# First version: hand-synchronised pre-LN attention and binarised FFN layer, software-pipelined over batches, with overlaid SBUF buffers and float32r hi/lo matmuls

A Trainium2 kernel in raw Bass, reviewed for correctness before it was run.

## The reference

~~~python
import numpy as np
import jax
import jax.numpy as jnp
def _softmax(x, axis=-1):
    return jax.nn.softmax(x, axis=axis)
def _gelu(x):
    return jax.nn.gelu(x, approximate=True)
def _silu(x):
    return jax.nn.silu(x)
def _sigmoid(x):
    return jax.nn.sigmoid(x)
def _layernorm(x, axis=-1, eps=1e-05):
    m = jnp.mean(x, axis=axis, keepdims=True)
    v = jnp.var(x, axis=axis, keepdims=True)
    return (x - m) / jnp.sqrt(v + eps)
def _scatter_add(tgt, idx, src, axis=0):
    return tgt.at[idx].add(src)
def _segment_sum(src, seg, n):
    return jax.ops.segment_sum(src, seg, n)
kernel_name = 'mk_seq_preln_d1_jaxref_r4_927b5d'
def setup_inputs(seed: int=0):
    np.random.seed(seed)
    _w = jnp.asarray
    def _L0_attn_setup():
        import jax, jax.numpy as jnp
        import numpy as np
        B, S, D = (4, 512, 256)
        def _gaussian_mask(seq_len, dtype):
            pos = jnp.arange(seq_len, dtype=dtype)
            center = seq_len / 2
            sigma = seq_len / 4
            m = jnp.exp(-0.5 * ((pos - center) / sigma) ** 2)
            return m[None, None, :]
        key = jax.random.key(seed)
        ks = jax.random.split(key, 9)
        sc = 1.0 / np.sqrt(D)
        return {'x': jax.random.normal(ks[0], (B, S, D), dtype=jnp.float32), 'Wq': jax.random.normal(ks[1], (D, D), dtype=jnp.float32) * sc, 'bq': jnp.zeros((D,), dtype=jnp.float32), 'Wk': jax.random.normal(ks[2], (D, D), dtype=jnp.float32) * sc, 'bk': jnp.zeros((D,), dtype=jnp.float32), 'Wv': jax.random.normal(ks[3], (D, D), dtype=jnp.float32) * sc, 'bv': jnp.zeros((D,), dtype=jnp.float32), 'Wo': jax.random.normal(ks[4], (D, D), dtype=jnp.float32) * sc, 'bo': jnp.zeros((D,), dtype=jnp.float32)}
    _L0_attn_in = _L0_attn_setup()
    def _L0_ffn_setup():
        import jax, jax.numpy as jnp
        import numpy as np
        def _binarize(w):
            alpha = jax.lax.stop_gradient(jnp.mean(jnp.abs(w), axis=1, keepdims=True))
            bw = alpha * jnp.sign(w)
            return w + jax.lax.stop_gradient(bw - w)
        key = jax.random.key(seed)
        k1, k2, k3, k4, k5 = jax.random.split(key, 5)
        D, H = (256, 1024)
        x = jax.random.normal(k1, (64, 196, D), dtype=jnp.float32)
        w1 = jax.random.normal(k2, (H, D), dtype=jnp.float32) * 0.02
        b1 = jax.random.normal(k3, (H,), dtype=jnp.float32) * 0.02
        w2 = jax.random.normal(k4, (D, H), dtype=jnp.float32) * 0.02
        b2 = jax.random.normal(k5, (D,), dtype=jnp.float32) * 0.02
        return {'x': x, 'w1': w1, 'b1': b1, 'w2': w2, 'b2': b2}
    _L0_ffn_in = _L0_ffn_setup()
    _d = {'L0_attn_x': _L0_attn_in['x'], 'L0_attn_Wq': _L0_attn_in['Wq'], 'L0_attn_bq': _L0_attn_in['bq'], 'L0_attn_Wk': _L0_attn_in['Wk'], 'L0_attn_bk': _L0_attn_in['bk'], 'L0_attn_Wv': _L0_attn_in['Wv'], 'L0_attn_bv': _L0_attn_in['bv'], 'L0_attn_Wo': _L0_attn_in['Wo'], 'L0_attn_bo': _L0_attn_in['bo'], 'L0_ffn_w1': _L0_ffn_in['w1'], 'L0_ffn_b1': _L0_ffn_in['b1'], 'L0_ffn_w2': _L0_ffn_in['w2'], 'L0_ffn_b2': _L0_ffn_in['b2']}
    _x0 = _d['L0_attn_x']
    _d['L0_attn_x'] = jax.random.normal(jax.random.fold_in(jax.random.key(seed), 1), (16, 1024, 256), dtype=_x0.dtype)
    del _x0
    return _d
def reference(L0_attn_x, L0_attn_Wq, L0_attn_bq, L0_attn_Wk, L0_attn_bk, L0_attn_Wv, L0_attn_bv, L0_attn_Wo, L0_attn_bo, L0_ffn_w1, L0_ffn_b1, L0_ffn_w2, L0_ffn_b2):
    def _L0_attn_ref(x, Wq, bq, Wk, bk, Wv, bv, Wo, bo):
        import jax, jax.numpy as jnp
        import numpy as np
        B, S, D = (4, 512, 256)
        def _gaussian_mask(seq_len, dtype):
            pos = jnp.arange(seq_len, dtype=dtype)
            center = seq_len / 2
            sigma = seq_len / 4
            m = jnp.exp(-0.5 * ((pos - center) / sigma) ** 2)
            return m[None, None, :]
        d = x.shape[-1]
        Q = x @ Wq.T + bq
        K = x @ Wk.T + bk
        V = x @ Wv.T + bv
        scores = jnp.einsum('bqd,bkd->bqk', Q, K) / jnp.sqrt(jnp.asarray(d, x.dtype))
        scores = scores * _gaussian_mask(x.shape[1], x.dtype)
        attn = jax.nn.softmax(scores, axis=-1)
        out = jnp.einsum('bqk,bkd->bqd', attn, V)
        return out @ Wo.T + bo
    def _L0_ffn_ref(x, w1, b1, w2, b2):
        import jax, jax.numpy as jnp
        import numpy as np
        def _binarize(w):
            alpha = jax.lax.stop_gradient(jnp.mean(jnp.abs(w), axis=1, keepdims=True))
            bw = alpha * jnp.sign(w)
            return w + jax.lax.stop_gradient(bw - w)
        bw1 = _binarize(w1)
        h = jnp.einsum('bsd,hd->bsh', x, bw1) + b1
        h = jax.nn.gelu(h, approximate=False)
        bw2 = _binarize(w2)
        out = jnp.einsum('bsh,dh->bsd', h, bw2) + b2
        return out
    x = L0_attn_x
    x = x + _L0_attn_ref(_layernorm(x, axis=-1), L0_attn_Wq, L0_attn_bq, L0_attn_Wk, L0_attn_bk, L0_attn_Wv, L0_attn_bv, L0_attn_Wo, L0_attn_bo)
    x = x + _L0_ffn_ref(_layernorm(x, axis=-1), L0_ffn_w1, L0_ffn_b1, L0_ffn_w2, L0_ffn_b2)
    return x
_drawn_inputs = setup_inputs
def setup_inputs(seed=0):
    import zlib
    import numpy as np
    out = dict(_drawn_inputs(seed))
    spreads = {'L0_attn_bq': (0.0, 0.8),
     'L0_attn_bk': (0.0, 2.0),
     'L0_attn_bv': (0.0, 0.1),
     'L0_attn_bo': (0.0, 0.1)}
    factors = {'L0_ffn_b1': 8.0, 'L0_ffn_b2': 2.948}
    for name, (base, spread) in spreads.items():
        noise = np.random.default_rng([zlib.crc32(name.encode()), seed]).standard_normal(out[name].shape)
        drawn = base * np.exp(spread * noise) if base else spread * noise
        out[name] = jnp.asarray(drawn.astype(out[name].dtype))
    for name, factor in factors.items():
        out[name] = (out[name] * factor).astype(out[name].dtype)
    return out
~~~

## The kernel

A first version; none has passed the check yet.

The kernel runs a pre-layernorm attention block and a sign-binarised FFN for 16 batches of 1024×256 in one raw program with per-engine streams and explicit semaphores. Wq/Wk and Wv/Wo are folded into `M` and `N` once. The key bias is folded in through `x+1`, and large products use float32r high and low parts to keep near-fp32 accuracy. While batch b finishes attention and its FFN, the rows, queries, keys and values of batch b+1 are prepared in PSUM banks that have become free. Buffers that are not live together share SBUF addresses, so the whole working set fits.

~~~python
from contextlib import ExitStack
import numpy as np
import concourse.bass as bass
from concourse import mybir
F32 = mybir.dt.float32
F32R = mybir.dt.float32r
ACT = mybir.ActivationFunctionType
ALU = mybir.AluOpType
AX_X = mybir.AxisListType.X
P = 128
HALF = 512
EPS = 1e-5
def gaussian_mask_row(seq, tiles):
    pos = np.arange(seq, dtype=np.float32)
    mask = np.exp(np.float32(-0.5) * ((pos - np.float32(seq / 2)) / np.float32(seq / 4)) ** 2)
    return np.ascontiguousarray(mask.astype(np.float32).reshape(P, tiles).T).reshape(-1)
def preln_attention_ffn(nc, x, Wq, bq, Wk, bk, Wv, bv, Wo, bo, w1, b1, w2, b2, mask, out):
    B, S, D = x.shape
    H = w1.shape[0]
    T = S // P
    C = D // P
    J = H // P
    N2 = S // HALF
    TH = T // N2
    PAIRS = B // 2
    QG = C * N2
    VG = T // 2
    SCALE = float(D) ** -0.5
    x_v = x.rearrange("b (p t) d -> b p t d", t=T)
    out_v = out.rearrange("b (p t) d -> b p t d", t=T)
    with ExitStack() as ctx:
        def sb(name, shape, dt=F32, stack=ctx):
            return stack.enter_context(nc.sbuf_tensor(name, shape, dt))
        def sem(name):
            return ctx.enter_context(nc.semaphore(name))
        ident = sb("ident", [P, P])
        ones = sb("ones", [P, P])
        mask_bc = sb("mask_bc", [P, S])
        bias_bc = sb("bias_bc", [P, D])
        b2_bc = sb("b2_bc", [P, D])
        alpha2_bc = sb("alpha2_bc", [P, D])
        alpha1 = sb("alpha1", [P, J])
        alpha2 = sb("alpha2", [P, C])
        cols = sb("cols", [P, J + 3 * C])
        ccol = sb("ccol", [P, C])
        wkt = sb("wkt", [P, C])
        Mh = sb("Mh", [P, C, D], F32R)
        Ml = sb("Ml", [P, C, D], F32R)
        Nh = sb("Nh", [P, C, D], F32R)
        Nl = sb("Nl", [P, C, D], F32R)
        sgn1 = sb("sgn1", [P, C, H], F32R)
        sgn2 = sb("sgn2", [P, J, D], F32R)
        xin = [sb(f"xin{s}", [P, T, D]) for s in range(2)]
        kh = sb("kh", [P, C, S], F32R)
        kl = sb("kl", [P, C, S], F32R)
        qh = sb("qh", [P, C, S], F32R)
        ql = sb("ql", [P, C, S], F32R)
        vh = sb("vh", [P, T, D], F32R)
        vl = sb("vl", [P, T, D], F32R)
        g = sb("g", [P, 2, S])
        ys = sb("ys", [P, 2, D])
        mhalf = sb("mhalf", [P, T])
        eps = sb("eps", [P, T])
        st1 = sb("st1", [P, T, 6])
        mv1 = sb("mv1", [P, T, 2])
        ve1 = sb("ve1", [P, T])
        rstd1 = sb("rstd1", [P, T])
        st2 = sb("st2", [P, T, 6])
        mv2 = sb("mv2", [P, T, 2])
        ve2 = sb("ve2", [P, T])
        rstd2 = sb("rstd2", [P, T])
        nmax = sb("nmax", [P, T])
        rsum = sb("rsum", [P, T])
        rinv = sb("rinv", [P, T])
        with ExitStack() as place:
            xn1 = sb("xn1", [P, T, D], F32, place)
            xn2 = sb("xn2", [P, T, D], F32, place)
        with ExitStack() as place:
            x2h = sb("x2h", [P, C, S], F32R, place)
            x2l = sb("x2l", [P, C, S], F32R, place)
            with ExitStack() as inner:
                xh = sb("xh", [P, C, S], F32R, inner)
                xl = sb("xl", [P, C, S], F32R, inner)
                kmf = sb("kmf", [P, C, S], F32, inner)
                prob = sb("prob", [P, 2, S], F32, inner)
                pth = sb("pth", [P, 2, S], F32R, inner)
                ptl = sb("ptl", [P, 2, S], F32R, inner)
            with ExitStack() as inner:
                sb("gap", [P, 3 * C * S], F32, inner)
                wq = sb("wq", [P, C, D], F32, inner)
                wk = sb("wk", [P, C, D], F32, inner)
                wv = sb("wv", [P, C, D], F32, inner)
                wo = sb("wo", [P, C, D], F32, inner)
                wkc = sb("wkc", [P, C, D], F32, inner)
                woT = sb("woT", [P, C, D], F32, inner)
                w1s = sb("w1s", [P, J, D], F32, inner)
                w2s = sb("w2s", [P, C, H], F32, inner)
                neg = sb("neg", [P, J, D], F32, inner)
                rows = sb("rows", [J + 3 * C, P], F32, inner)
                bvb = sb("bvb", [P, C, P], F32, inner)
                diag = sb("diag", [P, C, P], F32, inner)
            gh = sb("gh", [P, J, S], F32R, place)
            gl = sb("gl", [P, J, S], F32R, place)
        ps = ctx.enter_context(nc.psum_tensor("ps", [P, 8, HALF], F32))
        PT_BANK, OUT_BANK = 4, 6
        x_loaded = [sem(f"x_loaded{s}") for s in range(2)]
        wqk_loaded, wvo_loaded, wff_loaded, small_loaded = (
            sem(n) for n in ("wqk_loaded", "wvo_loaded", "wff_loaded", "small_loaded"))
        consts_set, cols_turned, prep_pe, prep_dve, prep_act = (
            sem(n) for n in ("consts_set", "cols_turned", "prep_pe", "prep_dve", "prep_act"))
        y_stored = sem("y_stored")
        stats1, aggr1, vareps1, rstd1_set, xn1_set, xbias_added = (
            sem(n) for n in ("stats1", "aggr1", "vareps1", "rstd1_set", "xn1_set", "xbias_added"))
        x_turned, xh_set, xl_set, km_set, kh_set, kl_set = (
            sem(n) for n in ("x_turned", "xh_set", "xl_set", "km_set", "kh_set", "kl_set"))
        q_summed, qh_set, ql_set, v_summed, vh_set, vl_set = (
            sem(n) for n in ("q_summed", "qh_set", "ql_set", "v_summed", "vh_set", "vl_set"))
        scored, max_set, exp_set, p_turned, pth_set, ptl_set, rinv_set, pv_summed, x1_set = (
            sem(n) for n in ("scored", "max_set", "exp_set", "p_turned", "pth_set", "ptl_set", "rinv_set",
                             "pv_summed", "x1_set"))
        stats2, aggr2, vareps2, rstd2_set, xn2_set, b2_added = (
            sem(n) for n in ("stats2", "aggr2", "vareps2", "rstd2_set", "xn2_set", "b2_added"))
        x2_turned, x2h_set, x2l_set, hidden, gelu_set, gh_set, gl_set = (
            sem(n) for n in ("x2_turned", "x2h_set", "x2l_set", "hidden", "gelu_set", "gh_set", "gl_set"))
        ffn_summed, ffn_scaled, y_set = (sem(n) for n in ("ffn_summed", "ffn_scaled", "y_set"))
        block = ctx.enter_context(nc.Block())
        def slot(s):
            return ps[:, 2 * s:2 * s + 2, :]
        def two(ap):
            return ap.rearrange("p (a n) -> p a n", a=2)
        def half(n):
            return slice(n * HALF, (n + 1) * HALF)
        def tile(t):
            return slice(t * P, (t + 1) * P)
        @block.sync
        def _(sp):
            sp.dma_start(xin[0][:], x_v[0]).then_inc(x_loaded[0], 16)
            sp.dma_start(w1s[:], w1.rearrange("(j p) d -> p j d", p=P)).then_inc(wff_loaded, 16)
            sp.dma_start(w2s[:], w2.rearrange("(c p) h -> p c h", p=P)).then_inc(wff_loaded, 16)
            sp.dma_start(xin[1][:], x_v[1]).then_inc(x_loaded[1], 16)
            def store_and_load(i, s, more):
                b = 2 * i + s
                for n in range(N2):
                    sp.wait_ge(y_set, T * b + TH * (n + 1))
                    sp.dma_start(out_v[b, :, n * TH:(n + 1) * TH, :],
                                 xin[s][:, n * TH:(n + 1) * TH, :]).then_inc(y_stored, 16)
                if more:
                    sp.wait_ge(y_stored, 16 * N2 * (b + 1))
                    sp.dma_start(xin[s][:], x_v[b + 2]).then_inc(x_loaded[s], 16)
            with sp.Fori(0, PAIRS - 1) as i:
                store_and_load(i, 0, True)
                store_and_load(i, 1, True)
            store_and_load(PAIRS - 1, 0, False)
            store_and_load(PAIRS - 1, 1, False)
            sp.wait_ge(y_stored, 16 * N2 * B)
        @block.gpsimd
        def _(pool):
            pool.memset(ident[:], 0.0).then_inc(consts_set, 1)
            pool.memset(ones[:], 1.0).then_inc(consts_set, 1)
            pool.memset(mhalf[:], -0.5).then_inc(consts_set, 1)
            pool.memset(eps[:], EPS).then_inc(consts_set, 1)
            pool.wait_ge(consts_set, 4)
            pool.affine_select(out=ident[:], in_=ident[:], compare_op=ALU.not_equal, fill=1.0, base=0,
                               pattern=[[-1, P]], channel_multiplier=1).then_inc(consts_set, 1)
            def rstd_attention(b):
                pool.wait_ge(aggr1, T * (b + 1))
                pool.tensor_tensor(ve1[:], mv1[:, :, 1], eps[:], ALU.add).then_inc(vareps1, 1)
                pool.wait_ge(vareps1, b + 1)
                pool.tensor_tensor(rstd1[:], ve1[:], mhalf[:], ALU.pow).then_inc(rstd1_set, 1)
            def rstd_ffn(b, q):
                pool.wait_ge(aggr2, T * b + q + 1)
                pool.tensor_tensor(ve2[:, q:q + 1], mv2[:, q, 1:2], eps[:, q:q + 1], ALU.add).then_inc(vareps2, 1)
                pool.wait_ge(vareps2, T * b + q + 1)
                pool.tensor_tensor(rstd2[:, q:q + 1], ve2[:, q:q + 1], mhalf[:, q:q + 1],
                                   ALU.pow).then_inc(rstd2_set, 1)
            def split_keys(b):
                for n in range(N2):
                    pool.wait_ge(kh_set, N2 * b + n + 1)
                    pool.tensor_tensor(kl[:, :, half(n)], kmf[:, :, half(n)],
                                       kh[:, :, half(n)].bitcast(F32), ALU.subtract).then_inc(kl_set, 1)
            def add_bias(b, s, t):
                if t == 0:
                    pool.wait_ge(xn1_set, T * (b + 1))
                pool.tensor_tensor(xin[s][:, t, :], xin[s][:, t, :], bias_bc[:], ALU.add).then_inc(xbias_added, 1)
            rstd_attention(0)
            split_keys(0)
            pool.wait_ge(prep_dve, 10)
            for t in range(T):
                add_bias(0, 0, t)
            def batch(i, s, more):
                b = 2 * i + s
                for q in range(TH):
                    rstd_ffn(b, q)
                if more:
                    rstd_attention(b + 1)
                for q in range(TH, T):
                    rstd_ffn(b, q)
                if more:
                    split_keys(b + 1)
                for j in range(J):
                    if j == 0:
                        pool.wait_ge(xn2_set, T * (b + 1))
                    pool.wait_ge(gelu_set, J * b + j + 1)
                    pool.tensor_tensor(xin[s][:, j, :], xin[s][:, j, :], b2_bc[:], ALU.add).then_inc(b2_added, 1)
                    pool.tensor_copy(gh[:, j, :], g[:, j % 2, :]).then_inc(gh_set, 1)
                for t in range(T):
                    if t == 0:
                        pool.wait_ge(b2_added, T * (b + 1))
                    pool.wait_ge(ffn_scaled, T * b + t + 1)
                    pool.tensor_tensor(xin[s][:, t, :], xin[s][:, t, :], ys[:, t % 2, :], ALU.add).then_inc(y_set, 1)
                    if more:
                        add_bias(b + 1, 1 - s, t)
            with pool.Fori(0, PAIRS - 1) as i:
                batch(i, 0, True)
                batch(i, 1, True)
            batch(PAIRS - 1, 0, True)
            batch(PAIRS - 1, 1, False)
        @block.scalar
        def _(act):
            act.dma_start(wq[:], Wq.rearrange("(c p) d -> p c d", p=P)).then_inc(wqk_loaded, 16)
            act.dma_start(wk[:], Wk.rearrange("(c p) d -> p c d", p=P)).then_inc(wqk_loaded, 16)
            act.dma_start(wv[:], Wv.rearrange("(c p) d -> p c d", p=P)).then_inc(wvo_loaded, 16)
            act.dma_start(wo[:], Wo.rearrange("(c p) d -> p c d", p=P)).then_inc(wvo_loaded, 16)
            act.dma_start(rows[0:J, :], b1.rearrange("(j p) -> j p", p=P)).then_inc(small_loaded, 16)
            for n, b_dram in enumerate((bq, bk, bv)):
                act.dma_start(rows[J + C * n:J + C * (n + 1), :],
                              b_dram.rearrange("(c p) -> c p", p=P)).then_inc(small_loaded, 16)
            act.dma_start(mask_bc[:], mask.partition_broadcast(P)).then_inc(small_loaded, 16)
            act.dma_start(bias_bc[:], bo.partition_broadcast(P)).then_inc(small_loaded, 16)
            act.dma_start(b2_bc[:], b2.partition_broadcast(P)).then_inc(small_loaded, 16)
            act.wait_ge(prep_pe, 1)
            act.activation(Mh[:].rearrange("p c d -> p (c d)"), ps[:, 0, :], ACT.Copy, scale=SCALE).then_inc(prep_act, 1)
            act.wait_ge(prep_pe, 4)
            act.activation(Nh[:].rearrange("p c d -> p (c d)"), ps[:, 3, :], ACT.Copy).then_inc(prep_act, 1)
            def hi_rows(b, n):
                act.wait_ge(x_turned, N2 * b + n + 1)
                act.activation(xh[:, :, half(n)], slot(n), ACT.Copy).then_inc(xh_set, 1)
            def hi_queries(b):
                for k in range(QG):
                    n, m = divmod(k, C)
                    act.wait_ge(q_summed, QG * b + k + 1)
                    act.activation(qh[:, m, half(n)], ps[:, PT_BANK + k, :], ACT.Identity,
                                   bias=ccol[:, m:m + 1]).then_inc(qh_set, 1)
            def hi_values(b):
                for k in range(VG):
                    act.wait_ge(v_summed, VG * b + k + 1)
                    act.activation(vh[:, 2 * k:2 * k + 2, :], two(ps[:, PT_BANK + k, :]), ACT.Copy).then_inc(vh_set, 1)
            def hi_keys(b):
                for n in range(N2):
                    act.wait_ge(km_set, N2 * b + n + 1)
                    act.activation(kh[:, :, half(n)], kmf[:, :, half(n)], ACT.Copy).then_inc(kh_set, 1)
            act.wait_ge(prep_dve, 5)
            for n in range(N2):
                hi_rows(0, n)
            hi_queries(0)
            hi_keys(0)
            hi_values(0)
            def exponentials(b, q):
                act.wait_ge(max_set, T * b + q + 1)
                if q == 0:
                    act.wait_ge(ffn_summed, T * b)
                act.activation(two(prob[:, q % 2, :]), slot(q % 2), ACT.Exp, bias=nmax[:, q:q + 1],
                               accum_out=rsum[:, q:q + 1]).then_inc(exp_set, 1)
            def hi_probs(b, q):
                act.wait_ge(p_turned, T * b + q + 1)
                act.activation(two(pth[:, q % 2, :]), ps[:, PT_BANK:PT_BANK + 2, :], ACT.Copy).then_inc(pth_set, 1)
            def batch(i, s, more):
                b = 2 * i + s
                exponentials(b, 0)
                for q in range(T - 1):
                    hi_probs(b, q)
                    exponentials(b, q + 1)
                if more:
                    hi_rows(b + 1, 0)
                hi_probs(b, T - 1)
                if more:
                    hi_rows(b + 1, 1)
                    hi_queries(b + 1)
                    hi_keys(b + 1)
                for n in range(N2):
                    act.wait_ge(x2_turned, N2 * b + n + 1)
                    act.activation(x2h[:, :, half(n)], slot(n), ACT.Copy).then_inc(x2h_set, 1)
                if more:
                    hi_values(b + 1)
                for j in range(J):
                    act.wait_ge(hidden, J * b + j + 1)
                    if j >= 2:
                        act.wait_ge(gl_set, J * b + j - 1)
                    act.activation(two(g[:, j % 2, :]), slot(1 + j % 2), ACT.Gelu, bias=cols[:, j:j + 1],
                                   scale=alpha1[:, j:j + 1]).then_inc(gelu_set, 1)
            with act.Fori(0, PAIRS - 1) as i:
                batch(i, 0, True)
                batch(i, 1, True)
            batch(PAIRS - 1, 0, True)
            batch(PAIRS - 1, 1, False)
        @block.vector
        def _(dve):
            def stats_attention(b, s, loads, tiles):
                for t in tiles:
                    if t == 0:
                        dve.wait_ge(x_loaded[s], 16 * loads)
                    dve.bn_stats(st1[:, t, :], xin[s][:, t, :]).then_inc(stats1, 1)
            def aggregate_attention(b):
                for t in range(T):
                    dve.bn_aggr(mv1[:, t, :], st1[:, t, :]).then_inc(aggr1, 1)
            def normalize_attention(b, s, tiles):
                for t in tiles:
                    if t == 0:
                        dve.wait_ge(rstd1_set, b + 1)
                    dve.tensor_scalar(xn1[:, t, :], xin[s][:, t, :], mv1[:, t, 0:1], rstd1[:, t:t + 1],
                                      ALU.subtract, ALU.mult).then_inc(xn1_set, 1)
            def lo_rows(b, n):
                dve.wait_ge(xh_set, N2 * b + n + 1)
                dve.tensor_tensor(xl[:, :, half(n)], slot(n), xh[:, :, half(n)].bitcast(F32),
                                  ALU.subtract).then_inc(xl_set, 1)
            def mask_keys(b, n):
                m = mask_bc[:, half(n)].unsqueeze(1).broadcast_to([P, C, HALF])
                dve.scalar_tensor_tensor(out=kmf[:, :, half(n)], in0=slot(n), scalar=1.0, in1=m,
                                         op0=ALU.add, op1=ALU.mult).then_inc(km_set, 1)
            def lo_queries(b):
                for k in range(QG):
                    n, m = divmod(k, C)
                    dve.wait_ge(qh_set, QG * b + k + 1)
                    dve.scalar_tensor_tensor(out=ql[:, m, half(n)], in0=ps[:, PT_BANK + k, :], scalar=ccol[:, m:m + 1],
                                             in1=qh[:, m, half(n)].bitcast(F32), op0=ALU.add,
                                             op1=ALU.subtract).then_inc(ql_set, 1)
            def lo_values(b):
                for k in range(VG):
                    dve.wait_ge(vh_set, VG * b + k + 1)
                    dve.tensor_tensor(vl[:, 2 * k:2 * k + 2, :], two(ps[:, PT_BANK + k, :]),
                                      vh[:, 2 * k:2 * k + 2, :].bitcast(F32), ALU.subtract).then_inc(vl_set, 1)
            def row_max(b, q):
                dve.wait_ge(scored, T * b + q + 1)
                dve.tensor_reduce(nmax[:, q:q + 1], slot(q % 2), mybir.AxisListType.XY, ALU.max,
                                  negate=True).then_inc(max_set, 1)
            def lo_probs(b, q):
                dve.wait_ge(pth_set, T * b + q + 1)
                dve.tensor_tensor(two(ptl[:, q % 2, :]), ps[:, PT_BANK:PT_BANK + 2, :],
                                  two(pth[:, q % 2, :].bitcast(F32)), ALU.subtract).then_inc(ptl_set, 1)
            def invert_sum(q):
                dve.reciprocal(rinv[:, q:q + 1], rsum[:, q:q + 1]).then_inc(rinv_set, 1)
            def add_attention(b, s, q):
                dve.wait_ge(pv_summed, T * b + q + 1)
                dve.wait_ge(rinv_set, T * b + q + 1)
                dve.wait_ge(xbias_added, T * b + q + 1)
                dve.scalar_tensor_tensor(out=xin[s][:, q, :], in0=ps[:, OUT_BANK + q % 2, 0:D], scalar=rinv[:, q:q + 1],
                                         in1=xin[s][:, q, :], op0=ALU.mult, op1=ALU.add).then_inc(x1_set, 1)
                dve.wait_ge(x1_set, T * b + q + 1)
                dve.bn_stats(st2[:, q, :], xin[s][:, q, :]).then_inc(stats2, 1)
                dve.wait_ge(stats2, T * b + q + 1)
                if q < T - 1:
                    invert_sum(q + 1)
                else:
                    normalize_ffn(b, s, q - 1)
                dve.bn_aggr(mv2[:, q, :], st2[:, q, :]).then_inc(aggr2, 1)
            def normalize_ffn(b, s, q):
                dve.wait_ge(rstd2_set, T * b + q + 1)
                dve.tensor_scalar(xn2[:, q, :], xin[s][:, q, :], mv2[:, q, 0:1], rstd2[:, q:q + 1],
                                  ALU.subtract, ALU.mult).then_inc(xn2_set, 1)
            stats_attention(0, 0, 1, range(T))
            dve.wait_ge(stats1, T)
            aggregate_attention(0)
            dve.wait_ge(wqk_loaded, 32)
            dve.tensor_reduce(wkt[:], wk[:], AX_X, ALU.add).then_inc(prep_dve, 1)
            dve.wait_ge(cols_turned, 1)
            dve.tensor_copy(cols[:], ps[:, 7, 0:J + 3 * C]).then_inc(prep_dve, 1)
            dve.wait_ge(prep_dve, 2)
            bq_c, bk_c, bv_c = (cols[:, J + C * n:J + C * (n + 1)] for n in range(3))
            dve.tensor_tensor(wkt[:], bk_c, wkt[:], ALU.subtract).then_inc(prep_dve, 1)
            dve.wait_ge(prep_dve, 3)
            for c in range(C):
                dve.scalar_tensor_tensor(out=wkc[:, c, :], in0=wkt[:, c:c + 1].broadcast_to([P, D]), scalar=1.0 / D,
                                         in1=wk[:, c, :], op0=ALU.mult, op1=ALU.add).then_inc(cols_turned, 1)
            for c in range(C):
                dve.tensor_scalar(bvb[:, c, :], ones[:], bv_c[:, c:c + 1], None, ALU.mult).then_inc(cols_turned, 1)
            normalize_attention(0, 0, range(T))
            dve.wait_ge(prep_pe, 3)
            dve.tensor_copy(woT[:].rearrange("p c d -> p (c d)"), ps[:, 2, :]).then_inc(prep_dve, 1)
            dve.tensor_scalar(ccol[:], ps[:, 1, 0:C], SCALE, None, ALU.mult).then_inc(prep_dve, 1)
            dve.wait_ge(prep_act, 1)
            dve.scalar_tensor_tensor(out=Ml[:].rearrange("p c d -> p (c d)"), in0=ps[:, 0, :], scalar=SCALE,
                                     in1=Mh[:].rearrange("p c d -> p (c d)").bitcast(F32), op0=ALU.mult,
                                     op1=ALU.subtract).then_inc(prep_dve, 1)
            dve.wait_ge(wff_loaded, 32)
            dve.tensor_reduce(alpha1[:], w1s[:], AX_X, ALU.add, apply_absolute_value=True).then_inc(prep_dve, 1)
            dve.tensor_reduce(alpha2[:], w2s[:], AX_X, ALU.add, apply_absolute_value=True).then_inc(prep_dve, 1)
            dve.wait_ge(prep_act, 2)
            dve.tensor_tensor(Nl[:].rearrange("p c d -> p (c d)"), ps[:, 3, :],
                              Nh[:].rearrange("p c d -> p (c d)").bitcast(F32), ALU.subtract).then_inc(prep_dve, 1)
            dve.wait_ge(prep_pe, 5)
            dve.wait_ge(small_loaded, 16 * 7)
            dve.tensor_tensor(bias_bc[:], ps[:, 4, 0:D], bias_bc[:], ALU.add).then_inc(prep_dve, 1)
            dve.wait_ge(prep_dve, 8)
            dve.tensor_scalar(alpha1[:], alpha1[:], 1.0 / D, None, ALU.mult).then_inc(prep_dve, 1)
            for c in range(C):
                dve.tensor_scalar(diag[:, c, :], ident[:], alpha2[:, c:c + 1], 1.0 / H, ALU.mult, ALU.mult).then_inc(prep_dve, 1)
            w2f, negf = w2s[:].rearrange("p c h -> p (c h)"), neg[:].rearrange("p j d -> p (j d)")
            w1f = w1s[:].rearrange("p j d -> p (j d)")
            dve.tensor_scalar(negf, w1f, 0.0, None, ALU.is_lt).then_inc(prep_dve, 1)
            dve.wait_ge(prep_dve, 14)
            dve.scalar_tensor_tensor(out=w1f, in0=w1f, scalar=0.0, in1=negf, op0=ALU.is_gt,
                                     op1=ALU.subtract).then_inc(prep_dve, 1)
            dve.wait_ge(prep_dve, 15)
            dve.tensor_scalar(negf, w2f, 0.0, None, ALU.is_lt).then_inc(prep_dve, 1)
            dve.wait_ge(prep_dve, 16)
            dve.scalar_tensor_tensor(out=w2f, in0=w2f, scalar=0.0, in1=negf, op0=ALU.is_gt,
                                     op1=ALU.subtract).then_inc(prep_dve, 1)
            dve.wait_ge(prep_pe, 6)
            dve.tensor_copy(alpha2_bc[:], ps[:, 4, D:2 * D]).then_inc(prep_dve, 1)
            for k in range(2 * C):
                dve.wait_ge(prep_pe, 7 + k)
                c, n = divmod(k, 2)
                dve.tensor_copy(sgn1[:, c, half(n)], ps[:, 4 + k, :]).then_inc(prep_dve, 1)
            for k in range(J // 2):
                dve.wait_ge(prep_pe, 7 + 2 * C + k)
                dve.tensor_copy(sgn2[:, 2 * k:2 * k + 2, :], two(ps[:, 4 + k, :])).then_inc(prep_dve, 1)
            for n in range(N2):
                lo_rows(0, n)
                mask_keys(0, n)
            lo_queries(0)
            lo_values(0)
            row_max(0, 0)
            def batch(i, s, more):
                b = 2 * i + s
                r, loads = 1 - s, i + 1 + s
                row_max(b, 1)
                lo_probs(b, 0)
                invert_sum(0)
                for q in range(T - 2):
                    if q == 4 and more:
                        dve.wait_ge(stats1, T * (b + 2))
                    row_max(b, q + 2)
                    lo_probs(b, q + 1)
                    if q >= 1:
                        normalize_ffn(b, s, q - 1)
                    if more:
                        if q in (2, 3):
                            stats_attention(b + 1, r, loads, range(TH * (q - 2), TH * (q - 1)))
                        if q == 4:
                            aggregate_attention(b + 1)
                        if q == 5:
                            normalize_attention(b + 1, r, range(T))
                    add_attention(b, s, q)
                if more:
                    lo_rows(b + 1, 0)
                lo_probs(b, T - 1)
                normalize_ffn(b, s, T - 3)
                if more:
                    lo_rows(b + 1, 1)
                add_attention(b, s, T - 2)
                if more:
                    mask_keys(b + 1, 0)
                add_attention(b, s, T - 1)
                if more:
                    mask_keys(b + 1, 1)
                normalize_ffn(b, s, T - 1)
                if more:
                    lo_queries(b + 1)
                for n in range(N2):
                    dve.wait_ge(x2h_set, N2 * b + n + 1)
                    if n == 0:
                        dve.wait_ge(x2_turned, N2 * (b + 1))
                    dve.tensor_tensor(x2l[:, :, half(n)], slot(n), x2h[:, :, half(n)].bitcast(F32),
                                      ALU.subtract).then_inc(x2l_set, 1)
                if more:
                    lo_values(b + 1)
                for j in range(J):
                    dve.wait_ge(gh_set, J * b + j + 1)
                    dve.tensor_tensor(gl[:, j, :], g[:, j % 2, :], gh[:, j, :].bitcast(F32),
                                      ALU.subtract).then_inc(gl_set, 1)
                if more:
                    row_max(b + 1, 0)
                for t in range(T):
                    dve.wait_ge(ffn_summed, T * b + t + 1)
                    if t >= 2:
                        dve.wait_ge(y_set, T * b + t - 1)
                    dve.tensor_tensor(ys[:, t % 2, :], ps[:, OUT_BANK + t % 2, 0:D], alpha2_bc[:],
                                      ALU.mult).then_inc(ffn_scaled, 1)
            with dve.Fori(0, PAIRS - 1) as i:
                batch(i, 0, True)
                batch(i, 1, True)
            batch(PAIRS - 1, 0, True)
            batch(PAIRS - 1, 1, False)
        @block.tensor
        def _(pe):
            def turn_rows(b, n):
                pe.wait_ge(xn1_set, T * b + TH * (n + 1))
                for t in range(TH):
                    for c in range(C):
                        last = pe.transpose(ps[:, 2 * n + c, tile(t)], xn1[:, TH * n + t, tile(c)], ident[:])
                last.then_inc(x_turned, 1)
            def queries(b, first):
                for k in range(QG):
                    n, m = divmod(k, C)
                    if m == 0:
                        pe.wait_ge(xl_set, N2 * b + n + 1)
                    if not first and k >= 2:
                        pe.wait_ge(x1_set, T * (b - 1) + T - 3 + k)
                    bank = ps[:, PT_BANK + k, :]
                    for c in range(C):
                        pe.matmul(bank, Mh[:, c, tile(m)], xh[:, c, half(n)], start=c == 0, stop=False)
                        pe.matmul(bank, Mh[:, c, tile(m)], xl[:, c, half(n)], start=False, stop=False)
                    for c in range(C):
                        last = pe.matmul(bank, Ml[:, c, tile(m)], xh[:, c, half(n)], start=False, stop=c == C - 1)
                    last.then_inc(q_summed, 1)
            def values(b):
                for k in range(VG):
                    pe.wait_ge(ql_set, QG * b + k + 1)
                    for t in range(2 * k, 2 * k + 2):
                        bank = ps[:, PT_BANK + k, (t % 2) * D:(t % 2 + 1) * D]
                        for c in range(C):
                            pe.matmul(bank, xh[:, c, tile(t)], Nh[:, c, :], start=c == 0, stop=False)
                            pe.matmul(bank, xh[:, c, tile(t)], Nl[:, c, :], start=False, stop=False)
                        for c in range(C):
                            last = pe.matmul(bank, xl[:, c, tile(t)], Nh[:, c, :], start=False, stop=c == C - 1)
                    last.then_inc(v_summed, 1)
            def scores(b, q):
                if q == 0:
                    pe.wait_ge(kl_set, N2 * (b + 1))
                    pe.wait_ge(ql_set, QG * (b + 1))
                for c in range(C):
                    for part, keys in ((qh, kh), (qh, kl), (ql, kh)):
                        for n in range(N2):
                            last = pe.matmul(ps[:, 2 * (q % 2) + n, :], part[:, c, tile(q)], keys[:, c, half(n)],
                                             start=c == 0 and part is qh and keys is kh,
                                             stop=c == C - 1 and part is ql)
                last.then_inc(scored, 1)
            def turn_probs(b, q):
                pe.wait_ge(exp_set, T * b + q + 1)
                if q >= 1:
                    pe.wait_ge(ptl_set, T * b + q)
                for t in range(T):
                    last = pe.transpose(ps[:, PT_BANK + t // TH, tile(t % TH)], prob[:, q % 2, tile(t)], ident[:])
                last.then_inc(p_turned, 1)
            def weigh_values(b, q):
                if q == 0:
                    pe.wait_ge(vl_set, VG * (b + 1))
                pe.wait_ge(ptl_set, T * b + q + 1)
                if q >= 2:
                    pe.wait_ge(x1_set, T * b + q - 1)
                bank = ps[:, OUT_BANK + q % 2, 0:D]
                for t in range(T):
                    pe.matmul(bank, pth[:, q % 2, tile(t)], vh[:, t, :], start=t == 0, stop=False)
                    pe.matmul(bank, pth[:, q % 2, tile(t)], vl[:, t, :], start=False, stop=False)
                for t in range(T):
                    last = pe.matmul(bank, ptl[:, q % 2, tile(t)], vh[:, t, :], start=False, stop=t == T - 1)
                last.then_inc(pv_summed, 1)
            pe.wait_ge(consts_set, 5)
            pe.wait_ge(small_loaded, 16 * 7)
            pe.transpose(ps[:, 7, 0:J + 3 * C], rows[:], ident[0:J + 3 * C, 0:J + 3 * C]).then_inc(cols_turned, 1)
            pe.wait_ge(wqk_loaded, 32)
            pe.wait_ge(cols_turned, 1 + 2 * C)
            for m in range(C):
                for c in range(C):
                    last = pe.matmul(ps[:, 0, m * D:(m + 1) * D], wq[:, c, tile(m)], wkc[:, c, :],
                                     start=c == 0, stop=c == C - 1)
            last.then_inc(prep_pe, 1)
            for m in range(C):
                for c in range(C):
                    last = pe.matmul(ps[:, 1, m:m + 1], wkc[:, c, tile(m)], cols[:, J + c:J + c + 1],
                                     start=c == 0, stop=c == C - 1)
            last.then_inc(prep_pe, 1)
            pe.wait_ge(wvo_loaded, 32)
            for e in range(C):
                for c in range(C):
                    last = pe.transpose(ps[:, 2, e * D + c * P:e * D + (c + 1) * P], wo[:, c, tile(e)], ident[:])
            last.then_inc(prep_pe, 1)
            pe.wait_ge(prep_dve, 4)
            for m in range(C):
                for e in range(C):
                    last = pe.matmul(ps[:, 3, m * D:(m + 1) * D], wv[:, e, tile(m)], woT[:, e, :],
                                     start=e == 0, stop=e == C - 1)
            last.then_inc(prep_pe, 1)
            for e in range(C):
                last = pe.matmul(ps[:, 4, 0:D], bvb[:, e, :], woT[:, e, :], start=e == 0, stop=e == C - 1)
            last.then_inc(prep_pe, 1)
            pe.wait_ge(prep_dve, 13)
            for c in range(C):
                last = pe.matmul(ps[:, 4, D + c * P:D + (c + 1) * P], ones[:], diag[:, c, :], start=True, stop=True)
            last.then_inc(prep_pe, 1)
            pe.wait_ge(prep_dve, 18)
            for k in range(2 * C):
                c, n = divmod(k, 2)
                for j in range(4):
                    last = pe.transpose(ps[:, 4 + k, tile(j)], w1s[:, 4 * n + j, tile(c)], ident[:])
                last.then_inc(prep_pe, 1)
            for k in range(J // 2):
                pe.wait_ge(prep_dve, 19 + k)
                for j in range(2):
                    for c in range(C):
                        last = pe.transpose(ps[:, 4 + k, j * D + c * P:j * D + (c + 1) * P],
                                            w2s[:, c, tile(2 * k + j)], ident[:])
                last.then_inc(prep_pe, 1)
            for n in range(N2):
                turn_rows(0, n)
            pe.wait_ge(prep_dve, 18 + 2 * C + J // 2)
            queries(0, True)
            values(0)
            scores(0, 0)
            def batch(i, s, more):
                b = 2 * i + s
                scores(b, 1)
                turn_probs(b, 0)
                for q in range(T - 2):
                    scores(b, q + 2)
                    turn_probs(b, q + 1)
                    weigh_values(b, q)
                if more:
                    turn_rows(b + 1, 0)
                turn_probs(b, T - 1)
                if more:
                    turn_rows(b + 1, 1)
                weigh_values(b, T - 2)
                weigh_values(b, T - 1)
                if more:
                    queries(b + 1, False)
                for n in range(N2):
                    pe.wait_ge(xn2_set, T * b + TH * (n + 1))
                    if more:
                        pe.wait_ge(km_set, N2 * (b + 1) + n + 1)
                    for t in range(TH):
                        for c in range(C):
                            last = pe.transpose(ps[:, 2 * n + c, tile(t)], xn2[:, TH * n + t, tile(c)], ident[:])
                    last.then_inc(x2_turned, 1)
                if more:
                    values(b + 1)
                for j in range(J):
                    if j == 0:
                        pe.wait_ge(x2l_set, N2 * (b + 1))
                    if j == 1 and more:
                        pe.wait_ge(vl_set, VG * (b + 1) + 2)
                    if j >= 2:
                        pe.wait_ge(gelu_set, J * b + j - 1)
                    for c in range(C):
                        for part in (x2h, x2l):
                            for n in range(N2):
                                last = pe.matmul(ps[:, 2 + 2 * (j % 2) + n, :], sgn1[:, c, tile(j)], part[:, c, half(n)],
                                                 start=c == 0 and part is x2h, stop=c == C - 1 and part is x2l)
                    last.then_inc(hidden, 1)
                if more:
                    scores(b + 1, 0)
                for t in range(T):
                    if t < 2 and more:
                        pe.wait_ge(vl_set, VG * (b + 1) + 3 + t)
                    if t >= 2:
                        pe.wait_ge(ffn_scaled, T * b + t - 1)
                    for j in range(J):
                        if t == 0:
                            pe.wait_ge(gl_set, J * b + j + 1)
                        pe.matmul(ps[:, OUT_BANK + t % 2, 0:D], gh[:, j, tile(t)], sgn2[:, j, :], start=j == 0, stop=False)
                        last = pe.matmul(ps[:, OUT_BANK + t % 2, 0:D], gl[:, j, tile(t)], sgn2[:, j, :],
                                         start=False, stop=j == J - 1)
                    last.then_inc(ffn_summed, 1)
            with pe.Fori(0, PAIRS - 1) as i:
                batch(i, 0, True)
                batch(i, 1, True)
            batch(PAIRS - 1, 0, True)
            batch(PAIRS - 1, 1, False)
_INS = ["L0_attn_x", "L0_attn_Wq", "L0_attn_bq", "L0_attn_Wk", "L0_attn_bk", "L0_attn_Wv", "L0_attn_bv",
        "L0_attn_Wo", "L0_attn_bo", "L0_ffn_w1", "L0_ffn_b1", "L0_ffn_w2", "L0_ffn_b2"]
def kernel(**inputs):
    import numpy as _np
    import concourse.bacc as _bacc
    from concourse import mybir as _mybir
    from concourse.bass_utils import run_bass_kernel_spmd as _run
    nc = _bacc.Bacc("TRN2", target_bir_lowering=False, num_devices=1)
    arrays, args = {}, []
    for name in _INS:
        a = _np.ascontiguousarray(inputs[name])
        arrays[f"in_{name}_dram"] = a
        args.append(nc.dram_tensor(f"in_{name}_dram", a.shape, _mybir.dt.from_np(a.dtype), kind="ExternalInput").ap())
    shape = tuple(inputs["L0_attn_x"].shape)
    mask = gaussian_mask_row(shape[1], shape[1] // P)
    arrays["mask_dram"] = mask
    args.append(nc.dram_tensor("mask_dram", mask.shape, _mybir.dt.from_np(mask.dtype), kind="ExternalInput").ap())
    args.append(nc.dram_tensor("out_dram", shape, F32, kind="ExternalOutput").ap())
    preln_attention_ffn(nc, *args)
    r = _run(nc, [arrays], core_ids=[0])
    return r.results[0]["out_dram"]
~~~

## The check

The check is the build for the chip, then a run in the instruction-level simulator with its race detector on. The run must end, and the outputs must be finite and agree with the reference within bounds. The ways it can end:

A. it passes
B. a data race: two accesses to the same memory (SBUF, PSUM or DRAM) that nothing orders, a PSUM bank conflict among them
C. a semaphore race: a wait that different increments can meet, or an increment or clear that is not ordered with a wait and can change what the wait sees
D. deadlock or hang: instructions wait on each other for ever, whether the build finds the cycle, the simulator stops, or the run times out
E. NaN or inf turns up in an output or on the way
F. wrong values: finite, but they differ from the reference by more than the check allows
G. a read of memory that was never written or still holds another tile's data, or an access out of bounds
H. the build refuses the kernel: no space, an operand or instruction that the hardware rules do not allow, or a check of the builder such as low-precision accumulation
I. the chip stops the program with an error

## The review, before the run

Constants: T=8, C=2, J=8, N2=2, TH=4, QG=VG=4, 16 batches, with 14 in `Fori` and two unrolled.

**SBUF overlays (highest risk).** `x2h`/`x2l` lie on `xn1`/`xn2`. `gh` rows 0–1, 2–3, 4–5, 6–7 lie on `xh`, `xl`, `kmf`, `prob`. `gl` rows 0–3 lie on `pth`/`ptl`. The weights sit behind `gap`, from `prob` on.
- `gh` over `xh`/`xl`: Pool waits for `gelu_set`, hence `hidden`, which PE issues after `values(b+1)`. `kmf` is read earlier in ACT's own order, which `gelu_set` covers, and Pool's own read of it is covered through `gh_set`, `gl_set` and `gelu_set` before j=4.
- `prob`, `pth`, `xh` of the next trip: ACT waits `ffn_summed, T * b`. DVE itself waits for all eight `ffn_summed` before it rewrites `xl`, `kmf`, `ptl`, `xn1`, `xn2`.
- `x2h` over `xn1`: `x2_turned` follows `turn_rows(b+1, ·)` on PE. `x2l` over `xn2`: `dve.wait_ge(x2_turned, N2 * (b + 1))` covers both halves.
- Weights under `prob`/`pth`/`ptl`: the first `exp` follows `scores(0,0)`, after all preparation.
- Size: about 107 KiB fixed, plus 16 KiB and 64 KiB, or 187 KiB. This fits in the roughly 208 KiB that the Trainium skill's SBUF page gives as usable.

**PSUM banks.** The skill's PSUM page says two engines may not touch one bank and quadrant together, even both reading. Each ACT/DVE pair here is chained (`x_turned`→`xh_set`→`lo_rows`, `max_set`→exp, `pth_set`→`lo_probs`).
- Scores slot q%2: reused after `turn_probs(q)` waited `exp_set`.
- Banks 4/5: `turn_probs` waits `ptl_set, T*b+q`. Query groups 0/1 follow `weigh_values(7)`. Hidden j=1 waits `vl_set` +2.
- Banks 6/7: queries k=2,3 wait `x1_set` T·b+7 and T·b+8. FFN t=0,1 wait `vl_set` +3 and +4. `weigh_values(b+1,0)` waits `ptl_set`, which DVE posts after the old `ffn_scaled`.
- Slots 0/1 for x2: `km_set` is awaited per half.
- Two groups in one bank (`values`, `M`, `N`) run one after the other, so a second `start` harms nothing.

**Counts.** `prep_dve` is 18 through `alpha2_bc`, 22 after `sgn1`, 26 after `sgn2`. The PE waits 4, 13, 18, 19+k, 26 match. `prep_pe` reaches 14. `cols_turned` is PE 1 plus DVE 4. DVE waits for 1 before its own increments and PE waits for 5. `small_loaded` has seven DMAs and is waited at 112. Slot loads: b=13 waits 8·16 on slot 0, b=14 waits 8·16 on slot 1; eight loads exist for each. Stores are awaited only at full totals (32 per batch, 512 at the end).

**Same-engine hazards.** DVE self-waits exist for `x1_set`, `stats2`, `rinv_set`, `stats1` and the preparation values. `alpha2_bc` has no direct wait, but PE's wait for 26 and `scored` order it. Pool waits `vareps*` and `b2_added`.

**Deadlock.** DVE's `normalize_ffn(6)` inside `add_attention(7)` needs `aggr2` of q=6, already issued. Pool's `rstd_attention(b+1)` sits between `rstd_ffn` 3 and 4. DVE aggregates at q=4 before it needs q=4's result at q=5. No cycle found.

**Layout and numerics.** Token p·T+t goes to column t·128+p, and the mask row is permuted the same way. `(xn+1)` against `wkc` gives K, because xn sums to zero and `wkc` rows sum to bk. SCALE is applied to both `Mh`/`Ml` and `ccol`. The bv and bo fold is valid since softmax rows sum to one. Signs, alpha1, alpha2 and exact Gelu match the reference.

**Operands.** Each DVE instruction has at most one PSUM input; Pool has none. Every float32r matmul operand is written as float32r.

**Least trusted.** The use of `sbuf_tensor` handles after their context closes, since every overlay depends on the allocator reusing those addresses. After that come Pool's `ALU.pow` and float32r outputs, which the code alone does not prove acceptable.

A 64%, B 8%, C 2%, D 4%, E 1%, F 7%, G 2%, H 11%, I 1%.
Forecast: A.

## The result

The version passed the check.

## Why

The pass settles that the kernel builds and runs to its end with no race reported and with values inside the bounds. No variant is shown, so every broken form below is not run and rests on the code.

**SBUF overlays.** `xn1`/`xn2` share bytes with `x2h`/`x2l`.
- ACT writes `x2h` only after `x2_turned`. PE posts that after both `turn_rows(b + 1, ·)` calls, so all reads of `xn1` are over.
- `x2l` is harder. Its half 0 covers floats 0–511 and 1024–1535, and the second range holds `xn2` rows t=4 and 5. PE's second group of transposes still has to read those rows.
- `dve.wait_ge(x2_turned, N2 * (b + 1))` at n == 0 makes DVE wait for both groups. Waiting for one group, as ACT does, would leave that read and write unordered (not run).

`gh` takes the bytes of `xh`, `xl`, `kmf` and `prob`.
- Pool's copy waits for `gelu_set`, which follows `hidden`. PE issues `hidden` after `values(b + 1)`, the last reader of `xh` and `xl`.
- For the way back, `act.wait_ge(ffn_summed, T * b)` holds ACT until the previous batch's FFN has read `gh` and `gl`. DVE waits for all eight `ffn_summed` in its own closing loop.
- `gap` is 3·C·S floats, exactly `xh`, `xl` and `kmf`. The staged weights therefore start at `prob`, which is first written after `scores(0, 0)`, when preparation is over.

**PSUM.** The Trainium skill's PSUM page makes it an error for two engines to touch one bank and quadrant at once, two reads included. Reader pairs are therefore chained: `max_set` before the exponential, `pth_set` before `lo_probs`, `xh_set` before `lo_rows`.

Reuse by PE follows the last reader:
- `pe.wait_ge(x1_set, T * (b - 1) + T - 3 + k)`, called for batch b+1, gives T·b+7 for k=2 and T·b+8 for k=3. Those are the reads of banks 6 and 7 by rows 6 and 7. A target one lower would let k=2 write bank 6 while row 6 could still be unread (not run).
- Hidden tile 1 needs banks 4 and 5, and waits for `vl_set` +2. FFN rows 0 and 1 need banks 6 and 7, and wait for +3 and +4.

**Counts.** `prep_dve` reaches 18 at `alpha2_bc`, 22 after `sgn1` and 26 after `sgn2`, which is `18 + 2 * C + J // 2`. `cols_turned` has two producers, but DVE's wait for 1 comes before its own four increments, so only PE can meet it. DMA semaphores are awaited only at totals that need every DMA issued so far.

**Progress.** Pool places `rstd_attention(b + 1)` after FFN rows 0–3. DVE aggregates batch b+1 in its turn q == 4, where it needs only row 3's `rstd2`. In turn 5 it needs row 4's, which Pool can reach by then. Moving the aggregation behind `normalize_ffn(b, s, q - 1)` of turn 5 would close a cycle (not run).

**Numbers.** Each low part is the fp32 value minus the stored high part, so it carries what the high part's float32r write drops, up to what its own float32r write drops in turn. Normalised rows sum to zero up to rounding and rows of `wkc` sum to `bk`, so `x + 1` yields the key bias. The mask row is permuted as the tokens are.

The evidence does not settle the size of the error margin, nor which waits are redundant because another chain already covers them.

## On a chip

No chip run is shown, so float32r rounding, `ALU.pow` on GpSimd and the timing remain open there. The skill's ScalarE page says the `Exp` and `Gelu` tables are approximations in different sets, and that a function missing from the active set gives wrong values without a fault, a case the compiler back end normally prevents by placing loads.

## The review in hindsight

The forecast was right. What carried it was working through most overlays in both directions and the main bank reuses: `gh` over `xh` through `hidden`, and the next batch's writes back through `ffn_summed`. It also saw that `dve.wait_ge(x2_turned, N2 * (b + 1))` "covers both halves", though it did not work out that rows 4 and 5 of `xn2` are the bytes at stake.

The places it trusted least were the reuse of addresses after a context closes, Pool's `ALU.pow` and the float32r outputs. Code alone could not close those, and the pass answers them for the build and the simulator. Holding 11% for a refused build was reasonable on that ground.

One point is thin. "No cycle found" rests on two local orders, and the longer chain through `split_keys(b + 1)`, `hi_keys`, `mask_keys` and `queries(b + 1)` is not written out. That chain does resolve, without a cycle. Pool has already posted row 7's `rstd2` before it waits for `kh_set`, and DVE issues both `mask_keys` calls before it waits on that `rstd2`.

## What to carry to other kernels

When two buffers share addresses, translate each written slice into offsets of the other buffer. A slice of one half in one layout can fall on rows of the other half in the second layout, so the wait must cover those readers.
In a software-pipelined kernel with hand-set semaphores, check each PSUM bank for its last reader before every new writer, and put numbers into the wait target. The skill's PSUM page counts two engines reading one bank and quadrant at once as a collision too, so such reader pairs also need an order.
